# Stage B start-up: order of the first loads, low parts and ranking on the vector engine, and seeding of the accumulator per batch

A Trainium2 kernel in raw Bass, reviewed for correctness before it was run.

## The reference

~~~python
import numpy as np
import jax
import jax.numpy as jnp
def _softmax(x, axis=-1):
    return jax.nn.softmax(x, axis=axis)
def _gelu(x):
    return jax.nn.gelu(x, approximate=True)
def _silu(x):
    return jax.nn.silu(x)
def _sigmoid(x):
    return jax.nn.sigmoid(x)
def _layernorm(x, axis=-1, eps=1e-05):
    m = jnp.mean(x, axis=axis, keepdims=True)
    v = jnp.var(x, axis=axis, keepdims=True)
    return (x - m) / jnp.sqrt(v + eps)
def _scatter_add(tgt, idx, src, axis=0):
    return tgt.at[idx].add(src)
def _segment_sum(src, seg, n):
    return jax.ops.segment_sum(src, seg, n)
kernel_name = 'mk_sandwich_d1_jaxref_r4_06d1b7'
def setup_inputs(seed: int=0):
    np.random.seed(seed)
    _w = jnp.asarray
    def _L0_attn_setup():
        import jax, jax.numpy as jnp
        import numpy as np
        D_MODEL = 256
        D_STATE = 16
        D_CONV = 4
        EXPAND = 2
        D_INNER = D_MODEL * EXPAND
        B = 1
        L = 512
        key = jax.random.key(seed)
        ks = jax.random.split(key, 8)
        s = lambda k, shape, scale: jax.random.normal(k, shape, dtype=jnp.float32) * scale
        return {'x': jax.random.normal(ks[0], (B, L, D_MODEL), dtype=jnp.float32), 'in_proj_w': s(ks[1], (D_INNER * 2, D_MODEL), D_MODEL ** (-0.5)), 'conv_w': s(ks[2], (D_INNER, 1, D_CONV), D_CONV ** (-0.5)), 'conv_b': jnp.zeros((D_INNER,), jnp.float32), 'x_proj_w': s(ks[3], (2 * D_STATE + 1, D_INNER), D_INNER ** (-0.5)), 'dt_proj_w': s(ks[4], (D_INNER, 1), 1.0), 'dt_proj_b': jnp.zeros((D_INNER,), jnp.float32), 'A_log': jnp.log(jnp.broadcast_to(jnp.arange(1, D_STATE + 1, dtype=jnp.float32), (D_INNER, D_STATE))), 'D': jnp.ones((D_INNER,), jnp.float32), 'out_proj_w': s(ks[5], (D_MODEL, D_INNER), D_INNER ** (-0.5))}
    _L0_attn_in = _L0_attn_setup()
    def _L0_ffn_setup():
        import jax, jax.numpy as jnp
        import numpy as np
        D, H, P, E, K, F = (256, 16, 64, 8, 2, 1024)
        B, S = (2, 512)
        NROT = 32
        BASE = 10000.0
        EPS = 1e-05
        def _ln(x, g, b):
            m = jnp.mean(x, -1, keepdims=True)
            v = jnp.mean(jnp.square(x - m), -1, keepdims=True)
            return (x - m) * jax.lax.rsqrt(v + EPS) * g + b
        def _rope(x):
            xr, xp = (x[..., :NROT], x[..., NROT:])
            half = NROT // 2
            inv = BASE ** (-jnp.arange(half, dtype=jnp.float32) / half)
            ang = jnp.arange(x.shape[2], dtype=jnp.float32)[:, None] * inv[None, :]
            cos, sin = (jnp.cos(ang), jnp.sin(ang))
            x1, x2 = (xr[..., :half], xr[..., half:])
            xr = jnp.concatenate([x1 * cos - x2 * sin, x1 * sin + x2 * cos], -1)
            return jnp.concatenate([xr, xp], -1)
        def _gate(x, Wsel):
            s = jax.nn.sigmoid(jnp.einsum('bsd,hed->bhse', x, Wsel))
            _, idx = jax.lax.top_k(s, K)
            mask = jax.nn.one_hot(idx, E, dtype=s.dtype).sum(-2)
            return s * mask
        def _moe_attn(x, Wq, Wk, Wv, Wo, Wsel_v, Wsel_o):
            q = _rope(jnp.einsum('bsd,hdp->bhsp', x, Wq))
            k = _rope(jnp.einsum('bsd,hdp->bhsp', x, Wk))
            gv = _gate(x, Wsel_v)
            v = jnp.einsum('bsd,bhse,hedp->bhsp', x, gv, Wv)
            att = jax.nn.softmax(jnp.einsum('bhsp,bhtp->bhst', q, k) / np.sqrt(P), axis=-1)
            o = jnp.einsum('bhst,bhtp->bhsp', att, v)
            go = _gate(x, Wsel_o)
            return jnp.einsum('bhsp,bhse,hepd->bsd', o, go, Wo)
        key = jax.random.key(seed)
        ks = jax.random.split(key, 10)
        f = lambda k, sh: jax.random.normal(k, sh, jnp.float32) * 0.02
        return dict(src=jax.random.normal(ks[0], (B, S, D), jnp.float32), Wq=f(ks[1], (H, D, P)), Wk=f(ks[2], (H, D, P)), Wv=f(ks[3], (H, E, D, P)), Wo=f(ks[4], (H, E, P, D)), Wsel_v=f(ks[5], (H, E, D)), Wsel_o=f(ks[6], (H, E, D)), ln1_g=jnp.ones(D, jnp.float32), ln1_b=jnp.zeros(D, jnp.float32), ln2_g=jnp.ones(D, jnp.float32), ln2_b=jnp.zeros(D, jnp.float32), W1=f(ks[7], (D, F)), b1=jnp.zeros(F, jnp.float32), W2=f(ks[8], (F, D)), b2=jnp.zeros(D, jnp.float32))
    _L0_ffn_in = _L0_ffn_setup()
    _d = {'L0_attn_x': _L0_attn_in['x'], 'L0_attn_in_proj_w': _L0_attn_in['in_proj_w'], 'L0_attn_conv_w': _L0_attn_in['conv_w'], 'L0_attn_conv_b': _L0_attn_in['conv_b'], 'L0_attn_x_proj_w': _L0_attn_in['x_proj_w'], 'L0_attn_dt_proj_w': _L0_attn_in['dt_proj_w'], 'L0_attn_dt_proj_b': _L0_attn_in['dt_proj_b'], 'L0_attn_A_log': _L0_attn_in['A_log'], 'L0_attn_D': _L0_attn_in['D'], 'L0_attn_out_proj_w': _L0_attn_in['out_proj_w'], 'L0_ffn_Wq': _L0_ffn_in['Wq'], 'L0_ffn_Wk': _L0_ffn_in['Wk'], 'L0_ffn_Wv': _L0_ffn_in['Wv'], 'L0_ffn_Wo': _L0_ffn_in['Wo'], 'L0_ffn_Wsel_v': _L0_ffn_in['Wsel_v'], 'L0_ffn_Wsel_o': _L0_ffn_in['Wsel_o'], 'L0_ffn_ln1_g': _L0_ffn_in['ln1_g'], 'L0_ffn_ln1_b': _L0_ffn_in['ln1_b'], 'L0_ffn_ln2_g': _L0_ffn_in['ln2_g'], 'L0_ffn_ln2_b': _L0_ffn_in['ln2_b'], 'L0_ffn_W1': _L0_ffn_in['W1'], 'L0_ffn_b1': _L0_ffn_in['b1'], 'L0_ffn_W2': _L0_ffn_in['W2'], 'L0_ffn_b2': _L0_ffn_in['b2']}
    _x0 = _d['L0_attn_x']
    _d['L0_attn_x'] = jax.random.normal(jax.random.fold_in(jax.random.key(seed), 1), (8, 512, 256), dtype=_x0.dtype)
    del _x0
    return _d
def reference(L0_attn_x, L0_attn_in_proj_w, L0_attn_conv_w, L0_attn_conv_b, L0_attn_x_proj_w, L0_attn_dt_proj_w, L0_attn_dt_proj_b, L0_attn_A_log, L0_attn_D, L0_attn_out_proj_w, L0_ffn_Wq, L0_ffn_Wk, L0_ffn_Wv, L0_ffn_Wo, L0_ffn_Wsel_v, L0_ffn_Wsel_o, L0_ffn_ln1_g, L0_ffn_ln1_b, L0_ffn_ln2_g, L0_ffn_ln2_b, L0_ffn_W1, L0_ffn_b1, L0_ffn_W2, L0_ffn_b2):
    def _L0_attn_ref(x, in_proj_w, conv_w, conv_b, x_proj_w, dt_proj_w, dt_proj_b, A_log, D, out_proj_w):
        import jax, jax.numpy as jnp
        import numpy as np
        D_MODEL = 256
        D_STATE = 16
        D_CONV = 4
        EXPAND = 2
        D_INNER = D_MODEL * EXPAND
        B = 1
        L = 512
        Bb = x.shape[0]
        xz = x @ in_proj_w.T
        x_ssm, z = jnp.split(xz, 2, axis=-1)
        xt = jnp.swapaxes(x_ssm, 1, 2)
        xc = jax.lax.conv_general_dilated(xt, conv_w, window_strides=(1,), padding=[(D_CONV - 1, 0)], feature_group_count=D_INNER, dimension_numbers=('NCH', 'OIH', 'NCH'))
        xc = xc + conv_b[None, :, None]
        xc = jax.nn.silu(jnp.swapaxes(xc, 1, 2))
        A = -jnp.exp(A_log)
        xp = xc @ x_proj_w.T
        dt_r = xp[..., :1]
        Bv = xp[..., 1:1 + D_STATE]
        Cv = xp[..., 1 + D_STATE:]
        dt = jax.nn.softplus(dt_r @ dt_proj_w.T + dt_proj_b)
        dA = jnp.exp(dt[..., None] * A)
        dBx = dt[..., None] * Bv[:, :, None, :] * xc[..., None]
        def step(h, inps):
            dA_t, dBx_t, C_t = inps
            h = dA_t * h + dBx_t
            y = jnp.einsum('bdn,bn->bd', h, C_t)
            return (h, y)
        h0 = jnp.zeros((Bb, D_INNER, D_STATE), x.dtype)
        _, ys = jax.lax.scan(step, h0, (jnp.swapaxes(dA, 0, 1), jnp.swapaxes(dBx, 0, 1), jnp.swapaxes(Cv, 0, 1)))
        y = jnp.swapaxes(ys, 0, 1) + xc * D
        return y * jax.nn.silu(z) @ out_proj_w.T
    def _L0_ffn_ref(src, Wq, Wk, Wv, Wo, Wsel_v, Wsel_o, ln1_g, ln1_b, ln2_g, ln2_b, W1, b1, W2, b2):
        import jax, jax.numpy as jnp
        import numpy as np
        D, H, P, E, K, F = (256, 16, 64, 8, 2, 1024)
        B, S = (2, 512)
        NROT = 32
        BASE = 10000.0
        EPS = 1e-05
        def _ln(x, g, b):
            m = jnp.mean(x, -1, keepdims=True)
            v = jnp.mean(jnp.square(x - m), -1, keepdims=True)
            return (x - m) * jax.lax.rsqrt(v + EPS) * g + b
        def _rope(x):
            xr, xp = (x[..., :NROT], x[..., NROT:])
            half = NROT // 2
            inv = BASE ** (-jnp.arange(half, dtype=jnp.float32) / half)
            ang = jnp.arange(x.shape[2], dtype=jnp.float32)[:, None] * inv[None, :]
            cos, sin = (jnp.cos(ang), jnp.sin(ang))
            x1, x2 = (xr[..., :half], xr[..., half:])
            xr = jnp.concatenate([x1 * cos - x2 * sin, x1 * sin + x2 * cos], -1)
            return jnp.concatenate([xr, xp], -1)
        def _gate(x, Wsel):
            s = jax.nn.sigmoid(jnp.einsum('bsd,hed->bhse', x, Wsel))
            _, idx = jax.lax.top_k(s, K)
            mask = jax.nn.one_hot(idx, E, dtype=s.dtype).sum(-2)
            return s * mask
        def _moe_attn(x, Wq, Wk, Wv, Wo, Wsel_v, Wsel_o):
            q = _rope(jnp.einsum('bsd,hdp->bhsp', x, Wq))
            k = _rope(jnp.einsum('bsd,hdp->bhsp', x, Wk))
            gv = _gate(x, Wsel_v)
            v = jnp.einsum('bsd,bhse,hedp->bhsp', x, gv, Wv)
            att = jax.nn.softmax(jnp.einsum('bhsp,bhtp->bhst', q, k) / np.sqrt(P), axis=-1)
            o = jnp.einsum('bhst,bhtp->bhsp', att, v)
            go = _gate(x, Wsel_o)
            return jnp.einsum('bhsp,bhse,hepd->bsd', o, go, Wo)
        src2 = _moe_attn(src, Wq, Wk, Wv, Wo, Wsel_v, Wsel_o)
        src = src + src2
        src = _ln(src, ln1_g, ln1_b)
        src2 = jax.nn.relu(src @ W1 + b1) @ W2 + b2
        src = src + src2
        return _ln(src, ln2_g, ln2_b)
    x = L0_attn_x
    x = x + _layernorm(_L0_attn_ref(_layernorm(x, axis=-1), L0_attn_in_proj_w, L0_attn_conv_w, L0_attn_conv_b, L0_attn_x_proj_w, L0_attn_dt_proj_w, L0_attn_dt_proj_b, L0_attn_A_log, L0_attn_D, L0_attn_out_proj_w), axis=-1)
    x = x + _layernorm(_L0_ffn_ref(_layernorm(x, axis=-1), L0_ffn_Wq, L0_ffn_Wk, L0_ffn_Wv, L0_ffn_Wo, L0_ffn_Wsel_v, L0_ffn_Wsel_o, L0_ffn_ln1_g, L0_ffn_ln1_b, L0_ffn_ln2_g, L0_ffn_ln2_b, L0_ffn_W1, L0_ffn_b1, L0_ffn_W2, L0_ffn_b2), axis=-1)
    return x
_drawn_inputs = setup_inputs
def setup_inputs(seed=0):
    import zlib
    import numpy as np
    out = dict(_drawn_inputs(seed))
    spreads = {'L0_attn_conv_b': (0.0, 0.1),
     'L0_attn_dt_proj_b': (0.0, 0.1),
     'L0_attn_D': (1.0, 0.2),
     'L0_ffn_ln1_g': (1.0, 0.2),
     'L0_ffn_ln1_b': (0.0, 0.1),
     'L0_ffn_ln2_g': (1.0, 0.2),
     'L0_ffn_ln2_b': (0.0, 0.1),
     'L0_ffn_b1': (0.0, 0.487),
     'L0_ffn_b2': (0.0, 0.1)}
    factors = {'L0_ffn_Wq': 8.0,
     'L0_ffn_Wk': 8.0,
     'L0_ffn_Wv': 8.0,
     'L0_ffn_Wo': 8.0,
     'L0_ffn_Wsel_v': 8.0,
     'L0_ffn_Wsel_o': 8.0}
    for name, (base, spread) in spreads.items():
        noise = np.random.default_rng([zlib.crc32(name.encode()), seed]).standard_normal(out[name].shape)
        drawn = base * np.exp(spread * noise) if base else spread * noise
        out[name] = jnp.asarray(drawn.astype(out[name].dtype))
    for name, factor in factors.items():
        out[name] = (out[name] * factor).astype(out[name].dtype)
    return out
~~~

## The kernel before

This version passed the check below.

Parts that the change does not touch are left out, as marked.

~~~python
from contextlib import ExitStack
import numpy as np
import concourse.bass as bass
from concourse import mybir
F32, F32R = mybir.dt.float32, mybir.dt.float32r
ALU = mybir.AluOpType
ACT = mybir.ActivationFunctionType
AX = mybir.AxisListType
P = 128
NB, S, D = 8, 512, 256
TT = S // P
KD = D // P
DI = 512
CB = DI // P
NS = 16
TAPS = 4
XP = 2 * NS + 1
H, E, HP, F = 16, 8, 64, 1024
PAIRS = H // 2
EP = E // 2
FB = F // P
NROT, BASE = 32, 10000.0
EPS = 1e-5
G = 2 * H * E
GP = G // PAIRS
BLOCKS = 2 * EP
LOW_ROW = P // 2
XPP = LOW_ROW + XP
Q_SCALE = HP ** -0.5
CREDIT = 1
class Norm:
    def __init__(self, ctx, nc, name, eps):
        sem = lambda what: ctx.enter_context(nc.semaphore(f"{name}_{what}"))
        buf = lambda what, n: ctx.enter_context(nc.sbuf_tensor(f"{name}_{what}b", [P, n], F32))
# ... lines 35 to 42 left out
    COMBINE = 6
# ... lines 44 to 84 left out
    COMBINE_POOL = 7
# ... lines 86 to 129 left out
def stage_a(nc, d, const):
    with ExitStack() as ctx:
        def sb(name, shape, dtype=F32):
            return ctx.enter_context(nc.sbuf_tensor(name, shape, dtype))
        def sem(name):
            return ctx.enter_context(nc.semaphore(name))
        ps = ctx.enter_context(nc.psum_tensor("ps_a", [P, 8, S], F32))
        ident = const["ident"]
        HALF = CB // 2
        SLOTS = 2 * NS
        RING, GROUP = 4, 4
        Y_BANK, DBX_BANK, B_BANK = 0, 2, 4
        EVEN, ODD = (6, 7), (7, 6)
        FIRST_BANK = dict(xnT=(6, 7), x=(0, 1, 2, 3), conv=(4, 5, 6, 7), xp=(0,), dt=(2, 3, 6, 7))
        BY_VECTOR = HALF
# ... lines 145 to 196 left out
        SOFT = CB + 4
        CH = CB // HALF
# ... lines 199 to 280 left out
        def _(pool):
# ... lines 282 to 286 left out
            def low_xp(b, par, weighed=None):
# ... lines 288 to 290 left out
                low = xp_parts[par][LOW_ROW:XPP, :]
                pool.tensor_tensor(low, xp[LOW_ROW:XPP, :], low.bitcast(F32), ALU.subtract).then_inc(xp_low_done, 1)
                pool.wait_ge(xp_low_done, b + 1)
            def gate_y(c, f):
# ... lines 295 to 353 left out
        def _(pe):
# ... lines 355 to 498 left out
            for m in range(BY_VECTOR, CB):
                convolve(0, m, first=True)
            pe.wait_ge(consts_loaded, all_consts)
            pe.wait_ge(fills, all_fills)
            project_xp(0, 0, first=True)
# ... lines 504 to 519 left out
        def _(act):
# ... lines 521 to 532 left out
            def keep_y(c, f, first=False):
                act.wait_ge(y_psum, c * SLOTS + (f + 1) * NS)
                if not first:
                    act.wait_ge(mo_psum, (c - 1) * 2 + 2)
                act.activation(half(yz, f), ps[:, Y_BANK:Y_BANK + HALF, :], ACT.Copy).then_inc(skip_done, 1)
            def exps():
                act.preload_act_table_set("natural_log_exp_and_others")
            def keep_input(b, first=False):
                if not first:
                    act.wait_ge(z_psum, b * CB)
                for k in range(KD):
                    act.wait_ge(xnT_psum, b * KD + k + 1)
                    act.activation(xnT[:, k, :], ps[:, head_bank("xnT", k, first), :], ACT.Copy).then_inc(xnT_done, 1)
            def keep_x(b, m, first=False):
                if m == 0 and not first:
                    act.wait_ge(dt_done, b * CH)
                act.wait_ge(xs_psum, b * CB + m + 1)
                act.activation(work[:, m, :], ps[:, head_bank("x", m, first), :], ACT.Copy).then_inc(xs_done, 1)
            def silu_z(i, m, has_tail):
                if m == 0:
# ... lines 553 to 565 left out
            def keep_xp(b, par, first=False):
# ... lines 567 to 570 left out
                bank = ps[0:XPP, head_bank("xp", 0, first), :]
                act.activation(xp_parts[par][:, :], bank, ACT.Copy).then_inc(xp_done, 1)
                act.activation(xp[0:XPP, :], bank, ACT.Copy).then_inc(xp_done, 1)
            def magnitudes(b, m, par, first=False):
                act.wait_ge(dt_psum, b * CB + m + 1)
# ... lines 576 to 596 left out
            def keep_out(c, part):
                if part == 0:
                    act.wait_ge(x1_done, CREDIT + c)
                act.wait_ge(mo_psum, c * 2 + part + 1)
                act.activation(mo[:, 2 * part:2 * part + 2, :].rearrange("p t c -> p (t c)"), ps[:, EVEN[part], :], ACT.Copy).then_inc(mo_done, 1)
            def keep_x2(c):
                act.wait_ge(x2T_stored, CREDIT + c * 16)
                for k in range(KD):
                    act.wait_ge(x2T_psum, c * KD + k + 1)
                    act.activation(x2T[:, k, :], ps[:, ODD[k], :], ACT.Copy).then_inc(x2T_done, 1)
            def sigmoid(c, part):
                if part == 0:
                    act.wait_ge(sg_stored, CREDIT + c * 16)
                act.wait_ge(sel_psum, c * 2 + part + 1)
                act.activation(sg[:, :, 2 * part:2 * part + 2, :].rearrange("p j t c -> p t j c"),
                               ps[:, ODD[part], :].rearrange("p (t j c) -> p t j c", t=2, j=PAIRS), ACT.Sigmoid).then_inc(sg_done, 1)
            def turn(i, par, has_tail, has_head):
                b, c = i + 1, i - 1
# ... lines 615 to 674 left out
            exps()
            act.wait_ge(consts_loaded, all_consts)
            act.activation(a_exp[:, :], a_log[:, :], ACT.Exp).then_inc(a_step, 1)
            act.wait_ge(a_step, 1)
# ... lines 679 to 697 left out
        def _(dve):
# ... lines 699 to 752 left out
            for m in range(BY_VECTOR):
                dve.wait_ge(xs_done, m + 1)
                for far in range(TAPS):
# ... lines 756 to 758 left out
                    else:
                        dve.wait_ge(pick_done, m * TAPS + far)
                        dve.scalar_tensor_tensor(out, work[:, m, 0:S - far], weight, out, ALU.mult, ALU.add).then_inc(pick_done, 1)
            dve.wait_ge(consts_loaded, all_consts)
            dve.tensor_tensor(d_diag[:, :, :], ident[:, :].unsqueeze(1).to_broadcast([P, CB, P]),
                              d_skip[:, :].unsqueeze(2).to_broadcast([P, CB, P]), ALU.mult).then_inc(pick_done, 1)
# ... lines 765 to 771 left out
def stage_b(nc, d, const, acc):
    with ExitStack() as ctx:
        def sb(name, shape, dtype=F32):
            return ctx.enter_context(nc.sbuf_tensor(name, shape, dtype))
        def parts(name, shape):
            return [sb(f"{name}_{part}", shape, F32R) for part in ("high", "low")]
        def sem(name):
            return ctx.enter_context(nc.semaphore(name))
        ps = ctx.enter_context(nc.psum_tensor("ps_b", [P, 8, S], F32))
# ... lines 781 to 784 left out
        GROUPS = TT * GP // E
        top, top_first = sb("top", [P, GROUPS]), sb("top_first", [P, GROUPS])
        far, hit, rank, left, picked = (sb(n, [P, GROUPS, E]) for n in ("far", "hit", "rank", "left", "picked"))
        def grouped(v):
            return v.rearrange("p t (g e) -> p (t g) e", e=E)
        def each(v):
# ... lines 791 to 812 left out
        gT = sb("gT", [P, S], F32R)
        prob = [sb(f"prob{h}", [P, TT, S]) for h in range(2)]
        RING = 4
        probT = parts("probT", [P, RING, S])
        og = prob[0]
        rot = prob[1]
        ogT = parts("ogT", [P, EP, S])
        consts_loaded, consts_done, zero_done = sem("consts_b_loaded"), sem("consts_b_done"), sem("zero_done")
        tables_loaded, scores_loaded, acc_loaded = sem("tables_loaded"), sem("scores_loaded"), sem("acc_loaded")
        top_done, rank_step, gates_done, held = sem("top_done"), sem("rank_step"), sem("gates_done"), sem("held")
        w_loaded, w_high, w_low = ({n: sem(f"{n}_{what}") for n in shapes} for what in ("loaded", "high_done", "low_done"))
        xT_loaded, xT_high, xT_low = sem("xT_loaded"), sem("xT_high_done"), sem("xT_low_done")
        raw_psum, rot_done, qk_done = sem("raw_psum"), sem("rot_done"), sem("qk_done")
        qk_high, qk_low = sem("qk_high_done"), sem("qk_low_done")
        v_psum, vg_done, vsum_done = sem("v_psum"), sem("vg_done"), sem("vsum_done")
        v_high, v_low = sem("v_high"), sem("v_low")
        s_psum, max_done, exp_done = sem("s_psum"), sem("max_done"), sem("exp_done")
        pT_psum, pT_high, pT_low, pv_psum = sem("pT_psum"), sem("pT_high"), sem("pT_low"), sem("pv_psum")
        gate_step, gT_psum, gT_high, gT_low = sem("gate_step"), sem("gT_psum"), sem("gT_high"), sem("gT_low")
# ... lines 832 to 834 left out
        N = BLOCKS
        VSUM = 2 * 2 * 3
        GATE = 3
        TOPS, RANK = 4, 13
        RAW, OUT = 0, 6
        PAIR_BANK = (4, 6, 4, 6)
        SPREAD_BANK = (6, 2, 4, 2)
        ATTEND_BANK = (4, 5)
        GT_BANK = 6
        HALVES = list(range(NROT // 2, NROT)) + list(range(NROT // 2))
# ... lines 845 to 848 left out
        def _(sp):
            for s in (v_psum, s_psum, out_psum, acc_done, vsum_done, og_done, xT_low, gate_step, top_done, rank_step):
                sp.sem_inc(s, CREDIT)
            def load_weights(j, names=tuple(shapes)):
                for n in names:
                    t = w_in[n]
                    sp.dma_start(t[:].unsqueeze(1), d[n][bass.ds(j, 1)].rearrange("j p a b c -> p j a b c")).then_inc(w_loaded[n], 16)
            def load_xT(b):
                sp.dma_start(xT_in[:, :, :].unsqueeze(1), d["xT"][bass.ds(b, 1)].rearrange("b p k s -> p b k s")).then_inc(xT_loaded, 16)
            def pair(j, more):
                if more:
                    for n in shapes:
                        sp.wait_ge(w_low[n], j + 1 if n == "wqk" else j * 2 + 2)
                    load_weights(j + 1)
                with sp.Fori(0, NB - 1) as b:
                    sp.wait_ge(xT_low, CREDIT + j * NB + b + 1)
                    load_xT(b + 1)
                if more:
                    sp.wait_ge(gates_done, j * NB + NB)
                    load_scores(j + 1)
                sp.wait_ge(xT_low, CREDIT + j * NB + NB)
                load_xT(0)
            def load_scores(j):
                sp.dma_start(scores_in[:, :, :].unsqueeze(1), d["scores"][bass.ds(j, 1)].rearrange("j p b t c -> p j (b t) c")).then_inc(scores_loaded, 16)
            sp.dma_start(vg[:, 0:2, :, :].rearrange("p t e n -> p (t e n)"), d["spread"]).then_inc(consts_loaded, 16)
            load_xT(0)
            load_weights(0, ("wqk",))
            for n, t in (("sin", sin), ("cos", cos)):
                sp.dma_start(t[:, :, :], d[n]).then_inc(tables_loaded, 16)
            load_weights(0, ("wv",))
            sp.dma_start(first[:, :], d["first"]).then_inc(scores_loaded, 16)
            load_scores(0)
            load_weights(0, ("wo",))
            with sp.Fori(0, PAIRS - 1) as j:
                pair(j, True)
            pair(PAIRS - 1, False)
        def turns(eng, start, batch, pair_start=None):
            def pair(j, more):
                if pair_start:
                    pair_start(j)
                with eng.Fori(0, NB - 1) as b:
                    batch(j * NB + b, j, b, True, False)
                batch(j * NB + (NB - 1), j, NB - 1, False, more)
            start()
# ... lines 893 to 896 left out
        def _(pool):
            def low_x(it):
                pool.wait_ge(xT_high, it + 1)
                pool.tensor_tensor(xT[1][:, :, :], xT_in[:, :, :], xT[0][:, :, :].bitcast(F32), ALU.subtract).then_inc(xT_low, 1)
            def low_wqk(j):
                pool.wait_ge(w_high["wqk"], j + 1)
                pool.tensor_tensor(wqk[1][:], w_in["wqk"][:], wqk[0][:].bitcast(F32), ALU.subtract).then_inc(w_low["wqk"], 1)
            def low_half(j, n, h):
                pool.wait_ge(w_high[n], j * 2 + h + 1)
                pool.tensor_tensor(w[n][1][:, h], w_in[n][:, h], w[n][0][:, h].bitcast(F32), ALU.subtract).then_inc(w_low[n], 1)
            def sum_values(it, h, half):
                at = slice(2 * half, 2 * half + 2)
                step = CREDIT + it * VSUM + h * 6 + half * 3
                pool.wait_ge(vg_done, it * 4 + h * 2 + half + 1)
                pool.tensor_tensor(v4[:, at, :, :], vg[:, at, 0:4, :], vg[:, at, 4:8, :], ALU.add).then_inc(vsum_done, 1)
                pool.wait_ge(vsum_done, step + 1)
                pool.tensor_tensor(v2[:, at, :, :], v4[:, at, 0:2, :], v4[:, at, 2:4, :], ALU.add).then_inc(vsum_done, 1)
                pool.wait_ge(vsum_done, step + 2)
                pool.tensor_tensor(v[:, h, at, :], v2[:, at, 0, :], v2[:, at, 1, :], ALU.add).then_inc(vsum_done, 1)
            def low_values(it, h):
                pool.wait_ge(v_high, it * 2 + h + 1)
                pool.tensor_tensor(vv[:, h, :, HP:2 * HP], v[:, h, :, :], vv[:, h, :, 0:HP].bitcast(F32), ALU.subtract).then_inc(v_low, 1)
            def low_outputs(it, e):
                pool.wait_ge(oT_high, it * N + e + 1)
                pool.tensor_tensor(ogT[1][:, e, :], og[:, e, :], ogT[0][:, e, :].bitcast(F32), ALU.subtract).then_inc(oT_low0, 1)
            def above(it, step, k, src):
                pool.wait_ge(top_done, CREDIT + it * TOPS + k + 1)
                pool.sem_inc(held, 1)
                pool.tensor_tensor(far[:, :, :], src, each(top), ALU.subtract).then_inc(rank_step, 1)
                pool.wait_ge(rank_step, step + 1)
                pool.sem_inc(held, 1)
                pool.tensor_scalar(hit[:, :, :], far[:, :, :], 0.0, None, ALU.is_ge).then_inc(rank_step, 1)
                pool.wait_ge(rank_step, step + 2)
                pool.tensor_tensor(rank[:, :, :], hit[:, :, :], first_g, ALU.mult).then_inc(rank_step, 1)
            def first_above(it, step, k):
                pool.wait_ge(top_done, CREDIT + it * TOPS + k + 1)
                pool.tensor_tensor(far[:, :, :], rank[:, :, :], each(top_first), ALU.subtract).then_inc(rank_step, 1)
                pool.wait_ge(rank_step, step + 1)
                pool.sem_inc(held, 1)
            def rank_one(it, b):
                above(it, CREDIT + it * RANK, 0, grouped(scores_in[:, bass.ds(b * TT, TT), :]))
            def rank_two(it, b):
# ... lines 939 to 945 left out
                pool.sem_inc(held, 1)
                pool.tensor_tensor(left[:, :, :], hit[:, :, :], grouped(scores_in[:, bass.ds(b * TT, TT), :]), ALU.add).then_inc(rank_step, 1)
            def rank_three(it):
                above(it, CREDIT + it * RANK + 7, 2, left[:, :, :])
            def rank_four(it, b):
                step = CREDIT + it * RANK + 10
                first_above(it, step, 3)
                pool.tensor_scalar(hit[:, :, :], far[:, :, :], 0.0, None, ALU.is_ge).then_inc(rank_step, 1)
                pool.wait_ge(rank_step, step + 2)
                pool.tensor_tensor(picked[:, :, :], picked[:, :, :], hit[:, :, :], ALU.add).then_inc(rank_step, 1)
                pool.wait_ge(rank_step, step + 3)
                pool.wait_ge(gate_step, CREDIT + it * GATE)
                pool.sem_inc(held, 1)
                pool.tensor_tensor(grouped(gates[:, :, :]), picked[:, :, :], grouped(scores_in[:, bass.ds(b * TT, TT), :]), ALU.mult).then_inc(gates_done, 1)
            def start():
                low_wqk(0)
                low_half(0, "wv", 0)
                low_half(0, "wv", 1)
                rank_one(0, 0)
                rank_two(0, 0)
                rank_three(0)
                rank_four(0, 0)
                pool.dma_start(acc[:, :, :, :], d["xT"].rearrange("b p k s -> p b k s")).then_inc(acc_loaded, 16)
            def pair_start(j):
                low_half(j, "wo", 0)
                low_half(j, "wo", 1)
            def batch(it, j, b, more, more_pairs):
                pool.wait_ge(qk_low, it + 1)
                coming, ahead = more or more_pairs, b + 1 if more else 0
                sum_values(it, 0, 0)
                if more_pairs:
                    low_wqk(j + 1)
# ... lines 978 to 987 left out
                if coming:
                    rank_two(it + 1, ahead)
                if more_pairs:
                    low_half(j + 1, "wv", 0)
                    low_half(j + 1, "wv", 1)
                if coming:
                    rank_three(it + 1)
                    rank_four(it + 1, ahead)
            pool.memset(out_gate[:, :, :], 0.0).then_inc(zero_done, 1)
            low_x(0)
            turns(pool, start, batch, pair_start)
        @block.tensor
        def _(pe):
            def product(out, left, right, start, stop):
                pe.matmul(out, left(0), right(0), start=start, stop=False)
                pe.matmul(out, left(0), right(1), start=False, stop=False)
                return pe.matmul(out, left(1), right(0), start=False, stop=stop)
            def project_raw(it, r):
                if r == 0:
                    pe.wait_ge(xT_low, CREDIT + it + 1)
                for c in range(KD):
                    mm = product(ps[:, RAW + r, :], lambda u: wqk[u][:, c, r, :], lambda u: xT[u][:, c, :], c == 0, c == KD - 1)
                mm.then_inc(raw_psum, 1)
            def values(it, h, t):
# ... lines 1012 to 1019 left out
                mm.then_inc(v_psum, 1)
            def scores(it, t):
                if t == 0:
                    pe.wait_ge(qk_low, it + 1)
# ... lines 1024 to 1050 left out
                bank, last = ATTEND_BANK[h], c == TT - 1
                if last:
                    pe.matmul(ps[0:HP, bank, :], vv[:, h, c, 0:HP], probT[1][:, n % RING, :], start=False, stop=False)
                mm = pe.matmul(ps[:, bank, :], vv[:, h, c, :], probT[0][:, n % RING, :], start=(c == 0), stop=last)
                if not last:
                    mm = pe.matmul(ps[0:HP, bank, :], vv[:, h, c, 0:HP], probT[1][:, n % RING, :], start=False, stop=False)
                mm.then_inc(pv_psum, 1)
            def spread_gates(it, p):
                if p == 0:
                    pe.wait_ge(gT_low, it + 1)
                elif p == 2:
                    pe.wait_ge(oT_done, it * 2 + 2)
                elif p == 3:
                    pe.wait_ge(og_done, CREDIT + it * EP + 2)
                for n in (2 * p, 2 * p + 1):
                    pe.matmul(ps[:, SPREAD_BANK[p] + n % 2, :], spread[:, n, :], gT[:, :], start=True, stop=True).then_inc(spread_psum, 1)
            def project(it, j, n):
                h, e = divmod(n, EP)
                if n == 0:
                    pe.wait_ge(w_low["wo"], j * 2 + 2)
                    pe.wait_ge(og_done, CREDIT + it * EP + 1)
                pe.wait_ge((oT_low0, oT_low1)[h], it * EP + e + 1)
# ... lines 1073 to 1079 left out
            def start():
                pe.wait_ge(w_low["wqk"], 1)
                project_raw(0, 0)
                project_raw(0, 1)
            def batch(it, j, b, more, more_pairs):
                pe.wait_ge(w_low["wv"], j * 2 + 2)
                values(it, 0, 0)
                values(it, 0, 1)
# ... lines 1088 to 1108 left out
                if more or more_pairs:
                    if more_pairs:
                        pe.wait_ge(w_low["wqk"], j + 2)
                    project_raw(it + 1, 0)
                spread_gates(it, 2)
                if more or more_pairs:
                    project_raw(it + 1, 1)
                spread_gates(it, 3)
                for n in range(N):
                    project(it, j, n)
            pe.wait_ge(consts_done, 1)
            turns(pe, start, batch)
        @block.scalar
        def _(act):
            def high_x(it):
                act.wait_ge(xT_loaded, it * 16 + 16)
                act.wait_ge(v_psum, CREDIT + it * 2 * TT)
                act.activation(xT[0][:, :, :], xT_in[:, :, :], ACT.Copy).then_inc(xT_high, 1)
            def high_wqk(j, used):
                act.wait_ge(w_loaded["wqk"], j * 16 + 16)
                if used is not None:
                    act.wait_ge(raw_psum, used)
                act.activation(wqk[0][:], w_in["wqk"][:], ACT.Copy).then_inc(w_high["wqk"], 1)
            def high_half(j, n, h):
                act.wait_ge(w_loaded[n], j * 16 + 16)
                act.activation(w[n][0][:, h], w_in[n][:, h], ACT.Copy).then_inc(w_high[n], 1)
            def high_qk(it):
                act.wait_ge(qk_done, it + 1)
                act.wait_ge(s_psum, CREDIT + it * 2 * TT)
                act.activation(qk[0][:, :, :], qk_full[:, :, :], ACT.Copy).then_inc(qk_high, 1)
            def exps(it, t):
                act.wait_ge(max_done, it * TT + t + 1)
# ... lines 1141 to 1143 left out
            def high_values(it, h):
                act.wait_ge(vsum_done, CREDIT + it * VSUM + h * 6 + 6)
                act.activation(vv[:, h, :, 0:HP], v[:, h, :, :], ACT.Copy).then_inc(v_high, 1)
            def high_probabilities(it, n):
                act.wait_ge(pT_psum, it * N + n + 1)
                if n >= RING:
                    act.wait_ge(pv_psum, it * N + n - RING + 1)
                act.activation(probT[0][:, n % RING, :], ps[:, n % TT, :], ACT.Copy).then_inc(pT_high, 1)
            def high_gates(it):
                act.wait_ge(gT_psum, it + 1)
                act.activation(gT[:, :], ps[:, GT_BANK, :], ACT.Copy).then_inc(gT_high, 1)
            def move_part(it, h):
                act.wait_ge(pv_psum, it * N + h * TT + TT)
                act.wait_ge(oT_done, it * 2 + h)
                here, other = slice(h * HP, (h + 1) * HP), slice((1 - h) * HP, (2 - h) * HP)
                act.activation(aside[here, :], ps[other, ATTEND_BANK[h], :], ACT.Copy).then_inc(part_moved, 1)
            def high_outputs(it, n):
                h, e = divmod(n, EP)
                act.wait_ge(og_done, CREDIT + it * EP + n // 2 + 1)
                if n == 0:
                    act.wait_ge(out_psum, CREDIT + it * KD)
                elif n >= EP:
                    act.wait_ge(e_psum, it * (N - 1) + n - EP + 1)
                gated = ps[:, SPREAD_BANK[n // 2] + n % 2, :] if h else og[:, e, :]
                act.activation(ogT[0][:, e, :], gated, ACT.Copy).then_inc(oT_high, 1)
            def start():
                act.preload_act_table_set("natural_log_exp_and_others")
                high_wqk(0, None)
                high_half(0, "wv", 0)
                high_half(0, "wv", 1)
                high_qk(0)
            def pair_start(j):
                act.wait_ge(out_psum, CREDIT + j * NB * KD)
                high_half(j, "wo", 0)
                high_half(j, "wo", 1)
            def batch(it, j, b, more, more_pairs):
                if more_pairs:
                    high_wqk(j + 1, it * 2 + 2)
                exps(it, 0)
                exps(it, 1)
# ... lines 1184 to 1197 left out
                high_outputs(it, 2)
                high_outputs(it, 3)
                if more_pairs:
                    high_half(j + 1, "wv", 0)
                    high_half(j + 1, "wv", 1)
                for n in range(EP, N):
                    high_outputs(it, n)
                if more or more_pairs:
                    high_qk(it + 1)
            act.wait_ge(consts_loaded, 16)
            act.activation(spread[:, :, :].rearrange("p b m -> p (b m)"), vg[:, 0:2, :, :].rearrange("p t e n -> p (t e n)"),
                           ACT.Copy).then_inc(consts_done, 1)
            high_x(0)
            turns(act, start, batch, pair_start)
        @block.vector
        def _(dve):
            def turn_raw(it):
                dve.wait_ge(raw_psum, it * 2 + 2)
                dve.tensor_tensor(rot[:, 2:4, :], ps[:, RAW:RAW + 2, :], sin[:, :, :], ALU.mult).then_inc(rot_done, 1)
                dve.wait_ge(rot_done, it * 3 + 1)
                dve.tensor_tensor(rot[:, 0:2, :], ps[:, RAW:RAW + 2, :], cos[:, :, :], ALU.mult).then_inc(rot_done, 1)
# ... lines 1219 to 1222 left out
                dve.wait_ge(vsum_done, CREDIT + it * VSUM)
                dve.wait_ge(rot_done, it * 3 + 3)
                dve.tensor_tensor(qk_full[:, :, :], rot[:, 0:2, :], rot[:, 2:4, :], ALU.add).then_inc(qk_done, 1)
            def low_qk(it):
                dve.wait_ge(qk_high, it + 1)
                dve.tensor_tensor(qk[1][:, :, :], qk_full[:, :, :], qk[0][:, :, :].bitcast(F32), ALU.subtract).then_inc(qk_low, 1)
            def gate_values(it, j, b, p):
                h, at = p // 2, 2 * (p % 2)
                if p == 0:
                    dve.wait_ge(gates_done, it + 1)
                dve.wait_ge(vsum_done, CREDIT + it * VSUM + (at // 2 * 3 + 1 if h else 0))
                dve.wait_ge(v_psum, CREDIT + it * 2 * TT + 2 * p + 2)
                dve.tensor_tensor(vg[:, at:at + 2, :, :], ps[:, PAIR_BANK[p]:PAIR_BANK[p] + 2, :].rearrange("p t (e n) -> p t e n", e=E),
                                  gates[:, at:at + 2, h * E:(h + 1) * E].unsqueeze(3).to_broadcast([P, 2, E, HP]),
                                  ALU.mult).then_inc(vg_done, 1)
            def maxima(it, t):
                dve.wait_ge(s_psum, CREDIT + it * 2 * TT + t * 2 + 2)
                dve.tensor_reduce(negmax[:, t, :], ps[:, score_bank(t):score_bank(t) + 2, :], AX.X, ALU.max, negate=True).then_inc(max_done, 1)
            def output_gates(it):
# ... lines 1242 to 1249 left out
            def low_probabilities(it, n):
                dve.wait_ge(pT_high, it * N + n + 1)
                dve.tensor_tensor(probT[1][:, n % RING, :], ps[:, n % TT, :], probT[0][:, n % RING, :].bitcast(F32),
                                  ALU.subtract).then_inc(pT_low, 1)
            def low_gates(it):
                dve.wait_ge(gT_high, it + 1)
                rows = slice(LOW_ROW, LOW_ROW + 2 * E)
                low = gT[rows, :]
                dve.tensor_tensor(low, ps[rows, GT_BANK, :], low.bitcast(F32), ALU.subtract).then_inc(gT_low, 1)
            def add_parts(it, h):
                here = slice(h * HP, (h + 1) * HP)
# ... lines 1261 to 1271 left out
            def low_outputs(it, e):
                n = EP + e
                dve.wait_ge(oT_high, it * N + n + 1)
                dve.tensor_tensor(ogT[1][:, e, :], ps[:, SPREAD_BANK[n // 2] + n % 2, :], ogT[0][:, e, :].bitcast(F32),
                                  ALU.subtract).then_inc(oT_low1, 1)
            def top_of(it, k, src):
                step = CREDIT + it * RANK
                dve.wait_ge(rank_step, step + (0, 3, 7, 10)[k])
                dve.tensor_reduce((top_first if k % 2 else top)[:, :], src, AX.X, ALU.max).then_inc(top_done, 1)
            def tops(it, j, b, k):
                if k == 0:
                    dve.wait_ge(scores_loaded, j * 16 + 32)
                top_of(it, k, (grouped(scores_in[:, bass.ds(b * TT, TT), :]), rank[:, :, :], left[:, :, :], rank[:, :, :])[k])
            def start():
                dve.wait_ge(tables_loaded, 32)
                turn_raw(0)
                swap_halves(0)
                rotate(0)
                low_qk(0)
                for k in range(TOPS):
                    tops(0, 0, 0, k)
            def batch(it, j, b, more, more_pairs):
                coming = (it + 1, j if more else j + 1, b + 1 if more else 0)
                gate_values(it, j, b, 0)
                maxima(it, 0)
                maxima(it, 1)
                gate_values(it, j, b, 1)
                maxima(it, 2)
                maxima(it, 3)
                gate_values(it, j, b, 2)
# ... lines 1302 to 1328 left out
                low_outputs(it, 2)
                low_outputs(it, 3)
                if more_pairs:
                    tops(*coming, 2)
                    low_qk(it + 1)
                    tops(*coming, 3)
                elif more:
                    tops(*coming, 3)
                    low_qk(it + 1)
                dve.wait_ge(acc_loaded, 16)
                dve.wait_ge(out_psum, CREDIT + it * KD + KD)
                dve.tensor_tensor(acc[:, bass.ds(b, 1), :, :], acc[:, bass.ds(b, 1), :, :], ps[:, OUT:OUT + KD, :].unsqueeze(1),
                                  ALU.add).then_inc(acc_done, 1)
            dve.wait_ge(consts_done, 1)
            dve.wait_ge(zero_done, 1)
            turns(dve, start, batch)
def stage_c(nc, d, const, acc):
    with ExitStack() as ctx:
        def sb(name, shape, dtype=F32):
            return ctx.enter_context(nc.sbuf_tensor(name, shape, dtype))
        def parts(name, shape):
            return [sb(f"{name}_{part}", shape, F32R) for part in ("high", "low")]
        def sem(name):
            return ctx.enter_context(nc.semaphore(name))
        ps = ctx.enter_context(nc.psum_tensor("ps_c", [P, 8, S], F32))
# ... lines 1354 to 1391 left out
        def _(sp):
# ... lines 1393 to 1398 left out
            with sp.Fori(0, NB) as i:
                sp.wait_ge(y_done, CREDIT + i)
                sp.dma_start(x1[:, :, :].unsqueeze(1), d["x1"][bass.ds(i, 1)].rearrange("b (t p) c -> p b t c", p=P)).then_inc(x1_loaded, 16)
                sp.wait_ge(y_done, CREDIT + i + 1)
                sp.dma_start(d["out"][bass.ds(i, 1)].rearrange("b (t p) c -> p b t c", p=P), y[:, :, :].unsqueeze(1)).then_inc(y_stored, 16)
            sp.wait_ge(y_stored, CREDIT + 16 * NB)
        @block.gpsimd
        def _(pool):
            def low_hidden(i, m):
                pool.wait_ge(h_high, i * FB + m + 1)
                pool.tensor_tensor(hT[1][:, m, :], h[:, m % 2, :], hT[0][:, m, :].bitcast(F32), ALU.subtract).then_inc(h_low, 1)
            def add_bias(i, has_back):
                pool.wait_ge(a_done, i + 1)
# ... lines 1412 to 1426 left out
            pool.wait_ge(vectors_loaded, all_vectors)
            pool.wait_ge(w_high, 2)
            pool.tensor_tensor(w2_parts[1][:, :, :], w2[:, :, :], w2_parts[0][:, :, :].bitcast(F32), ALU.subtract).then_inc(w2_low, 1)
            turns(pool, turn)
            finish(NB - 1)
        @block.tensor
        def _(pe):
            def product(out, left, right, start, stop):
                pe.matmul(out, left(0), right(0), start=start, stop=False)
                pe.matmul(out, left(0), right(1), start=False, stop=False)
# ... lines 1437 to 1493 left out
        def _(act):
            def take(b):
                act.activation(accT[:, :, :].unsqueeze(1), acc[:, bass.ds(b, 1)], ACT.Copy).then_inc(accT_done, 1)
            def keep_a(b):
                act.wait_ge(aT_psum, b + 1)
                act.activation(aT[0][:, :, :], ps[:, 2:4, :], ACT.Copy).then_inc(aT_high, 1)
            def relu(i, m):
                act.wait_ge(h_psum, i * FB + m + 1)
# ... lines 1502 to 1504 left out
            def high_hidden(i, m):
                act.wait_ge(h_done, i * FB + m + 1)
                act.activation(hT[0][:, m, :], h[:, m % 2, :], ACT.Copy).then_inc(h_high, 1)
            def hidden(i, blocks):
                for m in blocks:
# ... lines 1510 to 1530 left out
            for t, part in ((w1, w1_parts), (w2, w2_parts)):
                act.activation(part[0][:, :, :], t[:, :, :], ACT.Copy).then_inc(w_high, 1)
            keep_a(0)
            act.wait_ge(vectors_loaded, all_vectors)
# ... lines 1535 to 1538 left out
        def _(dve):
# ... lines 1540 to 1555 left out
            def low_a(b):
                dve.wait_ge(aT_high, b + 1)
                dve.tensor_tensor(aT[1][:, :, :], ps[:, 2:4, :], aT[0][:, :, :].bitcast(F32), ALU.subtract).then_inc(aT_low, 1)
            def stats2(c):
                dve.wait_ge(f_psum, c + 1)
# ... lines 1561 to 1595 left out
            norm1(0, first=True)
            dve.wait_ge(w_high, 1)
            dve.tensor_tensor(w1_parts[1][:, :, :], w1[:, :, :], w1_parts[0][:, :, :].bitcast(F32), ALU.subtract).then_inc(w1_low, 1)
            low_a(0)
            turns(dve, turn)
# ... lines 1601 to 1604 left out
def layout(inputs):
# ... lines 1606 to 1624 left out
    out["first"] = np.tile(np.arange(E, 0, -1, dtype=np.float32), (P, 1))
# ... lines 1626 to 1640 left out
    for name, parts in (("cos", (cos, cos, flat)), ("sin", (-sin, sin, 0 * flat))):
        table = np.tile(np.concatenate(parts), (2, 1))
# ... lines 1643 to 1654 left out
def program(nc, d):
    d["xT"] = nc.dram_tensor("xT_scratch", (NB, P, KD, S), F32, kind="Internal").ap()
    d["x1"] = nc.dram_tensor("x1_scratch", (NB, S, D), F32, kind="Internal").ap()
    d["c_rows"] = nc.dram_tensor("c_scratch", (NB, NS, S), F32, kind="Internal").ap()
    d["scores"] = nc.dram_tensor("scores_scratch", (PAIRS, P, NB, TT, GP), F32, kind="Internal").ap()
    with nc.sbuf_tensor("ident", [P, P], F32) as ident:
        const = {"ident": ident}
        stage_a(nc, d, const)
        with nc.sbuf_tensor("acc", [P, NB, KD, S], F32) as acc:
            stage_b(nc, d, const, acc)
            stage_c(nc, d, const, acc)
def kernel(**inputs):
# ... lines 1667 to 1670 left out
    d = {n[3:]: nc.dram_tensor(n, v.shape, mybir.dt.from_np(v.dtype), kind="ExternalInput").ap() for n, v in arrays.items()}
    d["out"] = nc.dram_tensor("out_0", (NB, S, D), F32, kind="ExternalOutput").ap()
# ... lines 1673 to 1676 left out
~~~

## The change

The change shortens the start of stage B. The first low parts of `xT`, `wqk` and `wv` move from the pool engine to the vector engine, the first ranking starts as soon as its own slice of the scores is in, and the `spread` constants are loaded later because only the gate products and the gate spread need them. The single large pool DMA that filled `acc` becomes eight sync-queue DMAs, one per batch of the first pair, placed behind the `xT` prefetches, and the vector engine waits only for the batch it is about to add to.

~~~diff
--- before.py
+++ after.py
@@ -818,8 +818,9 @@
         rot = prob[1]
         ogT = parts("ogT", [P, EP, S])
         consts_loaded, consts_done, zero_done = sem("consts_b_loaded"), sem("consts_b_done"), sem("zero_done")
         tables_loaded, scores_loaded, acc_loaded = sem("tables_loaded"), sem("scores_loaded"), sem("acc_loaded")
+        rank_loaded = sem("rank_loaded")
         top_done, rank_step, gates_done, held = sem("top_done"), sem("rank_step"), sem("gates_done"), sem("held")
         w_loaded, w_high, w_low = ({n: sem(f"{n}_{what}") for n in shapes} for what in ("loaded", "high_done", "low_done"))
         xT_loaded, xT_high, xT_low = sem("xT_loaded"), sem("xT_high_done"), sem("xT_low_done")
         raw_psum, rot_done, qk_done = sem("raw_psum"), sem("rot_done"), sem("qk_done")
@@ -854,34 +855,42 @@
                     t = w_in[n]
                     sp.dma_start(t[:].unsqueeze(1), d[n][bass.ds(j, 1)].rearrange("j p a b c -> p j a b c")).then_inc(w_loaded[n], 16)
             def load_xT(b):
                 sp.dma_start(xT_in[:, :, :].unsqueeze(1), d["xT"][bass.ds(b, 1)].rearrange("b p k s -> p b k s")).then_inc(xT_loaded, 16)
-            def pair(j, more):
+            def pair(j, more, seeds=False):
                 if more:
                     for n in shapes:
                         sp.wait_ge(w_low[n], j + 1 if n == "wqk" else j * 2 + 2)
                     load_weights(j + 1)
                 with sp.Fori(0, NB - 1) as b:
                     sp.wait_ge(xT_low, CREDIT + j * NB + b + 1)
                     load_xT(b + 1)
+                    if seeds:
+                        load_seed(b)
                 if more:
                     sp.wait_ge(gates_done, j * NB + NB)
                     load_scores(j + 1)
                 sp.wait_ge(xT_low, CREDIT + j * NB + NB)
                 load_xT(0)
+                if seeds:
+                    load_seed(NB - 1)
+            def load_seed(b):
+                sp.dma_start(acc[:, bass.ds(b, 1), :, :], d["xT"][bass.ds(b, 1)].rearrange("b p k s -> p b k s")).then_inc(acc_loaded, 16)
             def load_scores(j):
                 sp.dma_start(scores_in[:, :, :].unsqueeze(1), d["scores"][bass.ds(j, 1)].rearrange("j p b t c -> p j (b t) c")).then_inc(scores_loaded, 16)
-            sp.dma_start(vg[:, 0:2, :, :].rearrange("p t e n -> p (t e n)"), d["spread"]).then_inc(consts_loaded, 16)
             load_xT(0)
             load_weights(0, ("wqk",))
+            sp.dma_start(first[:, :], d["first"]).then_inc(rank_loaded, 16)
+            sp.dma_start(scores_in[:, 0:TT, :], d["scores"][0, :, 0, :, :]).then_inc(rank_loaded, 16)
             for n, t in (("sin", sin), ("cos", cos)):
                 sp.dma_start(t[:, :, :], d[n]).then_inc(tables_loaded, 16)
             load_weights(0, ("wv",))
-            sp.dma_start(first[:, :], d["first"]).then_inc(scores_loaded, 16)
-            load_scores(0)
+            sp.dma_start(vg[:, 0:2, :, :].rearrange("p t e n -> p (t e n)"), d["spread"]).then_inc(consts_loaded, 16)
+            sp.dma_start(scores_in[:, TT:NB * TT, :], d["scores"][0, :, 1:NB, :, :].rearrange("p b t c -> p (b t) c")).then_inc(scores_loaded, 16)
             load_weights(0, ("wo",))
-            with sp.Fori(0, PAIRS - 1) as j:
-                pair(j, True)
+            pair(0, True, True)
+            with sp.Fori(0, PAIRS - 2) as r:
+                pair(r + 1, True)
             pair(PAIRS - 1, False)
         def turns(eng, start, batch, pair_start=None):
             def pair(j, more):
                 if pair_start:
@@ -957,16 +966,12 @@
                 pool.wait_ge(gate_step, CREDIT + it * GATE)
                 pool.sem_inc(held, 1)
                 pool.tensor_tensor(grouped(gates[:, :, :]), picked[:, :, :], grouped(scores_in[:, bass.ds(b * TT, TT), :]), ALU.mult).then_inc(gates_done, 1)
             def start():
-                low_wqk(0)
-                low_half(0, "wv", 0)
-                low_half(0, "wv", 1)
                 rank_one(0, 0)
                 rank_two(0, 0)
                 rank_three(0)
                 rank_four(0, 0)
-                pool.dma_start(acc[:, :, :, :], d["xT"].rearrange("b p k s -> p b k s")).then_inc(acc_loaded, 16)
             def pair_start(j):
                 low_half(j, "wo", 0)
                 low_half(j, "wo", 1)
             def batch(it, j, b, more, more_pairs):
@@ -993,9 +998,8 @@
                 if coming:
                     rank_three(it + 1)
                     rank_four(it + 1, ahead)
             pool.memset(out_gate[:, :, :], 0.0).then_inc(zero_done, 1)
-            low_x(0)
             turns(pool, start, batch, pair_start)
         @block.tensor
         def _(pe):
             def product(out, left, right, start, stop):
@@ -1056,8 +1060,9 @@
                     mm = pe.matmul(ps[0:HP, bank, :], vv[:, h, c, 0:HP], probT[1][:, n % RING, :], start=False, stop=False)
                 mm.then_inc(pv_psum, 1)
             def spread_gates(it, p):
                 if p == 0:
+                    pe.wait_ge(consts_done, 1)
                     pe.wait_ge(gT_low, it + 1)
                 elif p == 2:
                     pe.wait_ge(oT_done, it * 2 + 2)
                 elif p == 3:
@@ -1115,9 +1120,8 @@
                     project_raw(it + 1, 1)
                 spread_gates(it, 3)
                 for n in range(N):
                     project(it, j, n)
-            pe.wait_ge(consts_done, 1)
             turns(pe, start, batch)
         @block.scalar
         def _(act):
             def high_x(it):
@@ -1166,12 +1170,14 @@
                     act.wait_ge(e_psum, it * (N - 1) + n - EP + 1)
                 gated = ps[:, SPREAD_BANK[n // 2] + n % 2, :] if h else og[:, e, :]
                 act.activation(ogT[0][:, e, :], gated, ACT.Copy).then_inc(oT_high, 1)
             def start():
-                act.preload_act_table_set("natural_log_exp_and_others")
                 high_wqk(0, None)
                 high_half(0, "wv", 0)
                 high_half(0, "wv", 1)
+                act.wait_ge(consts_loaded, 16)
+                act.activation(spread[:, :, :].rearrange("p b m -> p (b m)"), vg[:, 0:2, :, :].rearrange("p t e n -> p (t e n)"),
+                               ACT.Copy).then_inc(consts_done, 1)
                 high_qk(0)
             def pair_start(j):
                 act.wait_ge(out_psum, CREDIT + j * NB * KD)
                 high_half(j, "wo", 0)
@@ -1203,11 +1209,9 @@
                 for n in range(EP, N):
                     high_outputs(it, n)
                 if more or more_pairs:
                     high_qk(it + 1)
-            act.wait_ge(consts_loaded, 16)
-            act.activation(spread[:, :, :].rearrange("p b m -> p (b m)"), vg[:, 0:2, :, :].rearrange("p t e n -> p (t e n)"),
-                           ACT.Copy).then_inc(consts_done, 1)
+            act.preload_act_table_set("natural_log_exp_and_others")
             high_x(0)
             turns(act, start, batch, pair_start)
         @block.vector
         def _(dve):
@@ -1228,8 +1232,9 @@
                 dve.tensor_tensor(qk[1][:, :, :], qk_full[:, :, :], qk[0][:, :, :].bitcast(F32), ALU.subtract).then_inc(qk_low, 1)
             def gate_values(it, j, b, p):
                 h, at = p // 2, 2 * (p % 2)
                 if p == 0:
+                    dve.wait_ge(consts_done, 1)
                     dve.wait_ge(gates_done, it + 1)
                 dve.wait_ge(vsum_done, CREDIT + it * VSUM + (at // 2 * 3 + 1 if h else 0))
                 dve.wait_ge(v_psum, CREDIT + it * 2 * TT + 2 * p + 2)
                 dve.tensor_tensor(vg[:, at:at + 2, :, :], ps[:, PAIR_BANK[p]:PAIR_BANK[p] + 2, :].rearrange("p t (e n) -> p t e n", e=E),
@@ -1279,18 +1284,28 @@
                 dve.wait_ge(rank_step, step + (0, 3, 7, 10)[k])
                 dve.tensor_reduce((top_first if k % 2 else top)[:, :], src, AX.X, ALU.max).then_inc(top_done, 1)
             def tops(it, j, b, k):
                 if k == 0:
-                    dve.wait_ge(scores_loaded, j * 16 + 32)
+                    dve.wait_ge(scores_loaded, j * 16 + 16)
                 top_of(it, k, (grouped(scores_in[:, bass.ds(b * TT, TT), :]), rank[:, :, :], left[:, :, :], rank[:, :, :])[k])
+            def low_start(high, count, low, done):
+                dve.wait_ge(high[0], count)
+                dve.tensor_tensor(low[1], low[0], low[2].bitcast(F32), ALU.subtract).then_inc(done, 1)
             def start():
+                low_start((xT_high,), 1, (xT_in[:, :, :], xT[1][:, :, :], xT[0][:, :, :]), xT_low)
+                low_start((w_high["wqk"],), 1, (w_in["wqk"][:], wqk[1][:], wqk[0][:]), w_low["wqk"])
+                dve.wait_ge(rank_loaded, 32)
+                top_of(0, 0, grouped(scores_in[:, 0:TT, :]))
+                top_of(0, 1, rank[:, :, :])
+                low_start((w_high["wv"],), 1, (w_in["wv"][:, 0], wv[1][:, 0], wv[0][:, 0]), w_low["wv"])
+                low_start((w_high["wv"],), 2, (w_in["wv"][:, 1], wv[1][:, 1], wv[0][:, 1]), w_low["wv"])
+                top_of(0, 2, left[:, :, :])
                 dve.wait_ge(tables_loaded, 32)
                 turn_raw(0)
+                top_of(0, 3, rank[:, :, :])
                 swap_halves(0)
                 rotate(0)
                 low_qk(0)
-                for k in range(TOPS):
-                    tops(0, 0, 0, k)
             def batch(it, j, b, more, more_pairs):
                 coming = (it + 1, j if more else j + 1, b + 1 if more else 0)
                 gate_values(it, j, b, 0)
                 maxima(it, 0)
@@ -1334,13 +1349,12 @@
                     tops(*coming, 3)
                 elif more:
                     tops(*coming, 3)
                     low_qk(it + 1)
-                dve.wait_ge(acc_loaded, 16)
+                dve.wait_ge(acc_loaded, b * 16 + 16)
                 dve.wait_ge(out_psum, CREDIT + it * KD + KD)
                 dve.tensor_tensor(acc[:, bass.ds(b, 1), :, :], acc[:, bass.ds(b, 1), :, :], ps[:, OUT:OUT + KD, :].unsqueeze(1),
                                   ALU.add).then_inc(acc_done, 1)
-            dve.wait_ge(consts_done, 1)
             dve.wait_ge(zero_done, 1)
             turns(dve, start, batch)
 def stage_c(nc, d, const, acc):
     with ExitStack() as ctx:
~~~

## The check

The check is the build for the chip, then a run in the instruction-level simulator with its race detector on. The run must end, and the outputs must be finite and agree with the reference within bounds. The ways it can end:

A. it passes
B. a data race: two accesses to the same memory (SBUF, PSUM or DRAM) that nothing orders, a PSUM bank conflict among them
C. a semaphore race: a wait that different increments can meet, or an increment or clear that is not ordered with a wait and can change what the wait sees
D. deadlock or hang: instructions wait on each other for ever, whether the build finds the cycle, the simulator stops, or the run times out
E. NaN or inf turns up in an output or on the way
F. wrong values: finite, but they differ from the reference by more than the check allows
G. a read of memory that was never written or still holds another tile's data, or an access out of bounds
H. the build refuses the kernel: no space, an operand or instruction that the hardware rules do not allow, or a check of the builder such as low-precision accumulation
I. the chip stops the program with an error

## The review, before the run

**Accumulator seeds, the main risk.** `load_seed(b)` writes `acc[:, bass.ds(b, 1), :, :]` and adds 16 to `acc_loaded`. The vector engine reads that slice after `dve.wait_ge(acc_loaded, b * 16 + 16)`. The old code had one DMA and a wait for its whole count; now eight DMAs share the semaphore and the waits are partial.

- Seed 0 is issued once `xT_low` reaches 2, and seed 1 once it reaches 3, which is `low_x(1)`.
- That chain runs through load_xT(1), `high_x(1)` and `low_x(1)`. Nothing in it waits on `acc_loaded`, so seed 1 can be issued while seed 0 is in flight.
- The wait for 16 stands at the end of vector batch 0. The tensor engine runs `project_raw(1, 0)`, which needs `xT_low` at 3, before `project(0, j, n)`. So `low_x(1)` depends on neither this wait nor the add after it.
- Seeds 0 and 1 are therefore both unordered candidates for the 16 counts. The same holds for seeds b and b+1 at each wait up to b = 6.
- Seed b+2 is held back, because `high_x(b+2)` needs the values of batch b+1, whose banks should be freed by vector work after the wait of batch b. Only the last wait, 128, needs every increment.

The Trainium skill, "DMA: Bandwidth & Descriptors", says that completion is not FIFO per issuing engine, and that with two DMAs in flight on one semaphore the later one's increments can fill the earlier one's count. One sync queue is therefore no proof of order. In practice seed b has about a batch of time to land, so values would probably be right; the objection is to the synchronisation. Elsewhere in the visible code, start-up groups either have their own semaphore (`rank_loaded`, `tables_loaded`, `w_loaded[n]`) or are awaited in full.

**`xT_low` and `w_low`.** Sync gives the credit, vector gives the first `xT_low`, pool the rest. Pool's `low_x(1)` needs `xT_high` 2, which needs load_xT(1), which needs `xT_low` 2. The counts are forced. `w_low["wqk"]` at 1 and `w_low["wv"]` at 2 come from vector; pool's next ones follow the reload behind those same waits. Safe, also for overwriting `xT_in`, `xT[1]`, `wqk[1]` and `wv[1]`.

**Scores.** `rank_loaded` has two DMAs and is awaited at 32. Pool reads `first` and `scores_in` only after `top_done`, which follows that wait. The rest adds 16 to `scores_loaded`, so batch 1 of pair 0 waits for 16 and pair 1 for 32; `j * 16 + 16` matches. `load_scores(1)` follows `gates_done` 8. The slices `0:TT` and `TT:NB * TT` are disjoint and shapes agree at [P, 4, 32] and [P, 28, 32].

**`vg` and `spread`.** The scalar engine reads `vg[:, 0:2]` after `consts_loaded` and signals `consts_done`. The first vector write there is `gate_values` with p = 0, which now waits on it. The first tensor read of `spread` waits in `spread_gates` with p = 0. Safe.

**Deadlock.** Vector asks for rank steps 1, 4, 8 and 11; pool supplies 3, 4 and 3 after the credit, driven only by `top_done`. The scalar engine produces both `wv` high halves before waiting for `consts_loaded`, whose DMA is issued without a wait. `turn_raw(0)` needs only low parts made earlier. Seed 7 follows `gates_done` 8 and `xT_low` 9, both available before vector waits for 128. No cycle found.

**Loops.** Pair 0, then r = 0..5 giving pairs 1..6, then pair 7. Later pairs wait for at most 128, which stays met.

**Numerics and build.** The subtractions are the same fp32 operations with float32r outputs. Both SBUF inputs start at partition 0. `wv` must be a name in the elided declarations, which is likely beside `wqk`. The table preload now precedes all copies, which is harmless.

The least trustworthy place is `dve.wait_ge(acc_loaded, b * 16 + 16)` against `load_seed`.

A 29%, B 11%, C 52%, D 3%, E 1%, F 1%, G 1%, H 2%, I 0%.

Forecast: C.

## The result

The version failed with a semaphore race.

~~~text
SemaphoreRace: DVE (I-7663) waits for semaphore $168 acc_loaded >= 16, which can be met by SP (I-5017) (incremented it to 16) and also by SP (I-5017) (incremented it to 32): on hardware the wait may pass after either.
~~~

## Why

**The fault.** Two lines make it. `load_seed` issues one DMA per batch, each ending in `.then_inc(acc_loaded, 16)`. The vector engine asks for a partial count of that shared semaphore: `dve.wait_ge(acc_loaded, b * 16 + 16)`. Before the change there was one DMA and one increment, so a wait for 16 had only one way to be met.

**Order of events in pair 0.**
- Sync, trip b = 0: waits for `xT_low` at CREDIT + 0 + 0 + 1 = 2, then issues `load_xT(1)` and `load_seed(0)`, which takes `acc_loaded` to 16.
- Sync, trip b = 1: waits for `xT_low` at 3, then issues `load_xT(2)` and `load_seed(1)`, which takes it to 32.
- Sync waits on nothing that shows the first seed has landed.
- The third count of `xT_low` comes from `low_x(1)`, behind `high_x(1)`. That waits for `xT_loaded` at 32 and `v_psum` at 9, the values of batch 0.
- The tensor engine needs the same count in `project_raw(it + 1, 0)`, which stands before `project(it, j, n)`.
- Vector reaches its wait only at the end of batch 0, just before its wait for `out_psum`. So sync can pass its trip 1 wait before vector passes `acc_loaded >= 16`.

At that wait both seeds can be in flight. This matches the message: the wait `>= 16` is b = 0, and the two increments carry the same number I-5017, which fits one DMA in the body of the `Fori` met on two trips. `load_seed(NB - 1)` stands outside that loop.

The issue order on one queue does not help, because the increments belong to completions. Waiting for 128 in every batch would not work either. Seed 7 stands behind `gates_done` at 8 and `xT_low` at 9, which need later batches to run.

**Smallest repair (not run).** Let sync wait for each seed before it goes on, as a last line of `load_seed`:

`sp.wait_ge(acc_loaded, b * 16 + 16)`

Then seed b + 1 is issued only after seed b has fully landed. A count of 16 or more then always includes seed 0, and likewise for each later batch. This cures the hazard rather than hiding it. The seed DMA waits for nothing after issue, so the added wait closes no cycle. Its price is that sync cannot issue the next prefetch until the seed is in.

Vector may still see 32 instead of 16, but 32 then implies 16. The version before passed with a similar wait: `pool.wait_ge(w_high[n], j * 2 + h + 1)` on increments that the scalar engine issues one after the other. That suggests ordered increments are accepted, but nothing printed here shows it for DMAs that only the issuer's own wait for completion keeps apart.

A second way (not run) is one semaphore per seed in flight. A third (not run) is to issue seed b only after the vector add of batch b - 1.

**Not involved.** The message names none of the other moved work: `low_start`, `rank_loaded`, the changed `scores_loaded` count, the `consts_done` waits, or the earlier table preload.

**Not settled.** The run stopped at this message, so nothing shows whether the later waits (32 to 128) are clean. No run shows wrong values.

## On a chip

It could do harm. The Trainium skill, "DMA: Bandwidth & Descriptors", says a DMA's count arrives in parts from up to 16 engines, and that a later DMA's early parts can fill an earlier one's count; stale partitions were observed on trn2 in such a case. Here vector could add to a part of `acc` not yet seeded, and the late seed could then overwrite the sum; how likely that is with about a batch of time to land, nothing shown tells.

## The review in hindsight

The forecast C was right, and it named the very wait and DMA in the message. The deciding step was to ask whether anything between the two seeds depends on the wait. It followed `xT_low` at 3 through `high_x(1)` and `low_x(1)`, found that `project_raw(1, 0)` needs it before `project(0, j, n)`, and concluded that "`low_x(1)` depends on neither this wait nor the add after it".

It also refused to take the single sync queue as an order of completion. Finally, it kept the likely values apart from the synchronisation: "values would probably be right; the objection is to the synchronisation". That kept it from choosing A on timing grounds. No real flaw shows in the part the run tested.

## What to carry to other kernels

When one DMA is split into several on the same semaphore, look at every wait for less than the full total. For each, find the line that keeps the next DMA from being issued until all the earlier ones have landed or the wait has passed; issue order on one queue is not such a line. If there is none, use a semaphore per transfer in flight, or make the issuer wait for each completion.
